# A change to a kernel

A Trainium2 kernel in Tile. Each change is traced through the code before it is run; then its result is given, and at the end why.

## The inputs

From the reference program:

~~~python
kernel_name = 'mk_hybrid_d2_jaxref_r8_e64ec9'
~~~

The reference program's inputs, by name, type and shape:

~~~text
L0_attn_a_hidden_states: float32 [4, 1024, 128]
L0_attn_a_Wq: float32 [128, 128]
L0_attn_a_Wf: float32 [128, 128]
L0_attn_a_Wi: float32 [128, 128]
L0_attn_a_Wo: float32 [128, 128]
L0_attn_b_Wq: float32 [128, 128]
L0_attn_b_Wk: float32 [128, 128]
L0_attn_b_Wv: float32 [128, 1024]
L0_attn_b_Wo: float32 [1024, 128]
L0_ffn_gate_weight: float32 [8, 128]
L0_ffn_ln_gamma: float32 [128]
L0_ffn_ln_beta: float32 [128]
L0_ffn_wi: float32 [8, 128, 512]
L0_ffn_wo: float32 [8, 512, 128]
L0_ffn_conf_w1: float32 [64, 128]
L0_ffn_conf_b1: float32 [64]
L0_ffn_conf_w2: float32 [1, 64]
L0_ffn_conf_b2: float32 [1]
L0_ffn_comp_w: float32 [1, 128]
L0_ffn_comp_b: float32 [1]
L1_attn_a_Wq: float32 [128, 128]
L1_attn_a_bq: float32 [128]
L1_attn_a_Wk: float32 [128, 128]
L1_attn_a_bk: float32 [128]
L1_attn_a_Wv: float32 [128, 128]
L1_attn_a_bv: float32 [128]
L1_attn_a_Wo: float32 [128, 128]
L1_attn_a_bo: float32 [128]
L1_attn_b_W_attn: float32 [128, 384]
L1_attn_b_b_attn: float32 [384]
L1_attn_b_W_proj: float32 [128, 128]
L1_attn_b_b_proj: float32 [128]
L1_attn_b_temperature: float32 [1]
L1_ffn_w1_w: float32 [512, 128]
L1_ffn_w1_s: float32 [512]
L1_ffn_w2_w: float32 [512, 128]
L1_ffn_w2_s: float32 [512]
L1_ffn_h1_w: float32 [512, 512]
L1_ffn_h1_s: float32 [512]
L1_ffn_h2_w: float32 [512, 512]
L1_ffn_h2_s: float32 [512]
L1_ffn_w3_w: float32 [128, 512]
L1_ffn_w3_s: float32 [128]
~~~

## The kernel

This version passes the check below. Parts that the changes do not touch are left out, as marked.

~~~python
import math
from collections import deque
from contextlib import ExitStack, contextmanager
from functools import partial
import numpy as np
import concourse.bass as bass
import concourse.tile as tile
from concourse import mybir
from concourse._compat import with_exitstack
from concourse.masks import make_identity
F32 = mybir.dt.float32
I32 = mybir.dt.int32
# ... lines 13 to 15 left out
AX = mybir.AxisListType
P = 128
B, T = 4, 1024
NB = T // P
NT = B * NB
H = 16
DK = P // H
NE, CAP, NI = 8, 256, 512
NSLOT = NE * CAP
NH = 512
NEAR = 2 * NB + 4
EPS = 1e-5
BIG = 1e30
class Core:
    def __init__(self, ctx: ExitStack, tc: tile.TileContext):
        self.tc, self.nc = tc, tc.nc
        nc = tc.nc
        self.const = ctx.enter_context(tc.tile_pool(name="const", bufs=1))
        self.x = self.const.tile([P, NT, P], F32, name="x")
        self.ident = self.const.tile([P, P], F32, name="ident")
        make_identity(nc, self.ident)
        self.ones = self.const.tile([P, P], F32, name="ones")
        nc.gpsimd.memset(self.ones, 1.0)
        self.turn = 0
    @contextmanager
    def psum(self, name, singles, doubles):
        space = bass.MemoryType.PSUM
        with (
            self.tc.tile_pool(name=f"{name}_ps1", bufs=singles, space=space) as self.ps1,
            self.tc.tile_pool(name=f"{name}_ps2", bufs=doubles, space=space) as self.ps2,
        ):
            yield
    def bank(self):
        return self.ps1.tile([P, 512], F32, tag="bank", name="bank")
    def banks(self):
        return self.ps2.tile([P, 1024], F32, tag="banks", name="banks")
    def evacuate(self, out, in_):
        self.turn += 1
        if self.turn % 2:
            self.nc.scalar.copy(out, in_)
        else:
            self.nc.vector.tensor_copy(out, in_)
    def transpose(self, dst, srcs):
        for i in range(0, len(srcs), 4):
            part = srcs[i : i + 4]
            ps = self.bank()
            for j, src in enumerate(part):
                self.nc.tensor.transpose(ps[:, j * P : (j + 1) * P], src, self.ident)
            n = len(part) * P
            self.evacuate(dst[:, i * P : i * P + n], ps[:, :n])
# ... lines 66 to 86 left out
    def normed(self, pool, b, bufs=2):
        xn = pool.tile([P, NB, P], F32, tag="xn", name="xn", bufs=bufs)
        self.layernorm(pool, xn, self.x[:, b * NB : (b + 1) * NB, :], NB)
        xnT = pool.tile([P, T], F32, tag="xnT", name="xnT")
        self.transpose(xnT, [xn[:, t, :] for t in range(NB)])
        return xnT
    def load(self, pool, name, ap, engine=None):
        t = pool.tile(list(ap.shape), F32, tag=name, name=name)
        (engine or self.nc.sync).dma_start(t, ap)
        return t
    def add_to_x(self, t, ps):
        self.nc.vector.tensor_add(self.x[:, t, :], self.x[:, t, :], ps)
def gated_linear_attention(k: Core, wqf_d, wi_d, wo_rep_d, x_d, prepare, after):
    nc, tc = k.nc, k.tc
    scale = DK ** (-0.5)
    with tc.tile_pool(name="gla_w", bufs=1) as wp, tc.tile_pool(name="gla", bufs=2) as pool:
        for b in range(B):
# ... lines 104 to 107 left out
            if b == 0:
                wqf = k.load(wp, "gla_wqf", wqf_d, nc.scalar)
                wi = k.load(wp, "gla_wi", wi_d, nc.scalar)
                wo_rep = k.load(wp, "gla_wo", wo_rep_d, nc.scalar)
        wi_rep = wp.tile([P, DK, P], F32, name="wi_rep")
        cols = wi.rearrange("p (h j) -> p h j", j=DK)
# ... lines 114 to 118 left out
        prepare()
        following = iter(())
        for b in range(B):
            xnT = k.normed(pool, b)
            sm = pool.tile([P, NB, 2, P], F32, tag="sm", name="sm")
            for t in range(0, NB, 2):
                ps = k.bank()
# ... lines 126 to 135 left out
                nc.vector.tensor_reduce(nmax, logits, AX.X, ALU.max, negate=True)
                e = sm[:, t : t + 2].rearrange("p t g c -> p (t g) c")
                ssum = pool.tile([P, 4], F32, tag="ssum", name="ssum")
                for g in range(4):
                    nc.scalar.activation(
                        e[:, g, :], logits[:, g, :], AF.Exp, bias=nmax[:, g : g + 1],
                        accum_out=ssum[:, g : g + 1],
# ... lines 143 to 145 left out
                nc.vector.tensor_scalar_mul(rq, rq, scale)
# ... lines 147 to 154 left out
            for j in range(DK):
# ... lines 156 to 160 left out
                        rhs=xnT[:, c * 512 : (c + 1) * 512],
                        start=True,
                        stop=True,
                    )
                u = pool.tile([P, T], F32, tag="u", name="u")
                nc.vector.tensor_mul(u, kT, v)
# ... lines 167 to 173 stand in the diff
                for j in range(DK):
                    nc.tensor.matmul(
                        ps[:, :P],
                        lhsT=qs[:, j, t * P : (t + 1) * P],
                        rhs=wo_rep[:, j, :],
                        start=(j == 0),
# ... lines 180 to 185 stand in the diff
class Experts:
    def __init__(self, k: Core, pool, dram, gateT_d, gamma_d, beta_d, wi_d, wo_d):
        nc = k.nc
        self.gateT = k.load(pool, "gateT", gateT_d)
        self.gamma = k.load(pool, "gamma", gamma_d)
        self.beta = k.load(pool, "beta", beta_d)
        self.wi = pool.tile([P, NE, NI], F32, name="moe_wi")
        self.wo = pool.tile([P, NE, NI // P, P], F32, name="moe_wo")
        for e in range(0, NE, 2):
            nc.sync.dma_start(self.wi[:, e : e + 2, :], wi_d[e : e + 2].rearrange("e p i -> p e i"))
            for j in (e, e + 1):
                nc.sync.dma_start(self.wo[:, j], wo_d[j].rearrange("(c p) h -> p c h", p=P))
        self.less = pool.tile([P, NE], F32, name="less")
        nc.gpsimd.iota(
            self.less, [[1, NE]], base=-NE, channel_multiplier=0, allow_small_or_imprecise_dtypes=True
        )
        self.spare = pool.tile([P, NT], F32, name="spare")
        nc.gpsimd.iota(
            self.spare, [[P, NT]], base=NSLOT, channel_multiplier=1, allow_small_or_imprecise_dtypes=True
        )
        self.before = pool.tile([P, P], F32, name="before")
        nc.gpsimd.affine_select(
            out=self.before, in_=k.ones, pattern=[[1, P]], compare_op=ALU.is_ge, fill=0.0,
            base=-1, channel_multiplier=-1,
        )
        self.carry = pool.tile([P, NE, NB], F32, name="carry")
        nc.gpsimd.memset(self.carry, 1.0)
        nc.gpsimd.memset(self.carry[:, :, 0:1], 0.0)
        self.taken = pool.tile([P, NE], F32, name="taken")
        self.weight = pool.tile([P, NT], F32, name="weight")
        self.slot = pool.tile([P, NT], I32, name="slot")
        self.slots = dram.tile([NSLOT + NT * P, P], F32, name="slots")
        self.sent = []
        self.answers = [dram.tile([NSLOT, P], F32, name=f"answers{i}") for i in range(2)]
        zero = pool.tile([P, P], F32, name="zero")
        nc.gpsimd.memset(zero, 0.0)
        for i in range(NSLOT // P):
            nc.scalar.dma_start(self.slots[i * P : (i + 1) * P, :], zero)
def dispatch(k: Core, m: Experts, pool, name, b, tags):
# ... lines 225 to 227 left out
    shape = [P, NB, NE]
    def tile_of(name, shape=(P, NB), dtype=F32):
        return pool.tile(list(shape), dtype, tag=f"d_{name}", name=f"d_{name}", bufs=1)
# ... lines 231 to 238 left out
    yield
# ... lines 240 to 258 left out
    yield
    z = pool.tile([P, NB, P], F32, tag=tags[0], name="z", bufs=1)
    for to, i in ((z, 1), (x, 0)):
        for t in range(NB):
            nc.scalar.activation(
                to[:, t, :], x[:, t, :], AF.Identity, bias=shift[:, i, t : t + 1], scale=r[:, i, t : t + 1]
            )
        yield
    zT = pool.tile([P, T], F32, tag=tags[1], name="zT", bufs=1)
    for i in range(0, NB, 4):
        ps = k.bank()
        for j in range(4):
            nc.tensor.transpose(ps[:, j * P : (j + 1) * P], z[:, i + j, :], k.ident)
        nc.scalar.activation(zT[:, i * P : (i + 4) * P], ps, AF.Identity, bias=m.beta, scale=m.gamma)
    yield
    lg_ps = k.bank()
    for t in range(NB):
        nc.tensor.matmul(
            lg_ps[:, t * NE : (t + 1) * NE], lhsT=zT[:, t * P : (t + 1) * P], rhs=m.gateT,
            start=True, stop=True,
        )
    lg = tile_of("lg", shape)
    nc.vector.tensor_copy(lg, lg_ps[:, : NB * NE].rearrange("p (t e) -> p t e", e=NE))
    top = tile_of("top")
    nc.vector.tensor_reduce(top, lg, AX.X, ALU.max)
    top_b = top.unsqueeze(2).to_broadcast(shape)
    less_b = m.less.unsqueeze(1).to_broadcast(shape)
    onehot = tile_of("onehot", shape)
# ... lines 287 to 289 left out
    nc.vector.tensor_reduce(who, onehot, AX.X, ALU.min)
    nc.vector.tensor_tensor(onehot, less_b, who.unsqueeze(2).to_broadcast(shape), ALU.is_equal)
    nc.vector.tensor_tensor(lg, lg, top_b, ALU.subtract)
    nc.scalar.activation(lg, lg, AF.Exp)
    yield
    flat = onehot.rearrange("p t e -> p (t e)")
    ps = k.bank()
    n = NB * NE
    nc.tensor.matmul(ps[:, :n], lhsT=m.before, rhs=flat, start=True, stop=True)
    nc.tensor.matmul(ps[:, n : 2 * n], lhsT=k.ones, rhs=flat, start=True, stop=True)
    by_expert = ps[:, : 2 * n].rearrange("p (i t e) -> p i e t", i=2, e=NE)
    counts = tile_of("counts", [P, 2, NE, NB])
    nc.vector.tensor_copy(counts, by_expert)
    weight = m.weight[:, cut]
    nc.vector.tensor_reduce(weight, lg, AX.X, ALU.add)
    nc.vector.reciprocal(weight, weight)
    ranks = tile_of("ranks", [P, NE, NB])
# ... lines 307 to 313 left out
    yield
# ... lines 315 to 317 left out
    nc.vector.tensor_reduce(rank, ranks.rearrange("p e t -> p t e"), AX.X, ALU.add)
# ... lines 319 to 322 left out
    nc.vector.tensor_scalar(base, who, float(NE), float(CAP), ALU.add, ALU.mult)
# ... lines 324 to 329 left out
    to_i = pool.tile([P, NB], I32, tag="d_to_i", name="d_to_i", bufs=2)
# ... lines 331 to 334 left out
    yield
    for t in range(NB):
# ... lines 337 to 341 left out
        )
        k.tc.declare_no_dep(sent.ins, group=f"sent_{name}", reason="rows of their own")
        m.sent.append(sent.ins.name)
        k.tc.add_to_no_dep_group(f"sent_{name}", sent.ins)
        if t % 4 == 3:
            yield
def experts(k: Core, m: Experts, which, pool):
    nc, x = k.nc, k.x
    answers = m.answers[which]
    for e in range(NE):
        rows = slice(e * CAP, (e + 1) * CAP)
        given = pool.tile([P, CAP // P, P], F32, tag="given", name="given", bufs=NE)
        load = nc.sync.dma_start(given, m.slots[rows, :].rearrange("(a p) f -> p a f", p=P))
        for name in m.sent:
            k.tc.add_manual_dep(
                load.ins, name,
                mybir.DependencyInfo(mybir.DependencyClass.Sync, mybir.DependencyReason.DATA),
            )
        ps = k.bank()
        for a in range(CAP // P):
            nc.tensor.transpose(ps[:, a * P : (a + 1) * P], given[:, a, :], k.ident)
        givenT = pool.tile([P, CAP], F32, tag="givenT", name="givenT")
        nc.vector.tensor_scalar(givenT, ps[:, :CAP], m.gamma, m.beta, ALU.mult, ALU.add)
        hps = k.banks()
        for c in range(NI // P):
            nc.tensor.matmul(
                hps[:, c * CAP : (c + 1) * CAP],
                lhsT=m.wi[:, e, c * P : (c + 1) * P],
                rhs=givenT,
                start=True,
                stop=True,
            )
        hid = pool.tile([P, NI // P, CAP], F32, tag="hid", name="hid")
        nc.scalar.activation(hid.rearrange("p c s -> p (c s)"), hps, AF.Gelu)
        ops = k.bank()
        for a in range(CAP // P):
            for c in range(NI // P):
                nc.tensor.matmul(
                    ops[:, a * P : (a + 1) * P],
                    lhsT=hid[:, c, a * P : (a + 1) * P],
                    rhs=m.wo[:, e, c, :],
                    start=(c == 0),
                    stop=(c == NI // P - 1),
                )
        answer = pool.tile([P, CAP // P, P], F32, tag="answer", name="answer")
        nc.vector.tensor_copy(answer.rearrange("p a f -> p (a f)"), ops[:, :CAP])
        nc.scalar.dma_start(answers[rows, :].rearrange("(a p) f -> p a f", p=P), answer)
    for t in range(NT):
        got = pool.tile([P, P], F32, tag="got", name="got", bufs=4)
        nc.gpsimd.indirect_dma_start(
# ... lines 392 to 399 left out
class Pairs:
    def __init__(self, k: Core, pool, dram, name, held, near):
        nc = k.nc
        self.k, self.name, self.at, self.held = k, name, near, held
        self.rows = 62
        self.q = [pool.tile([P, T], F32R, name=f"{name}_q{i}") for i in range(held)]
        self.k_ = [pool.tile([P, T], F32R, name=f"{name}_k{i}") for i in range(held)]
        for t in self.q:
            nc.gpsimd.memset(t.bitcast(F32), 0.0)
        for t in self.k_:
            nc.gpsimd.memset(t.bitcast(F32), 1.0)
        full = pool.tile([P, 2, P], F32, name="full")
        nc.gpsimd.memset(full, 0.0)
        nc.gpsimd.tensor_copy(full[:, 0, :], k.ident)
        nc.gpsimd.affine_select(
            out=full[:, 1, :], in_=full[:, 1, :], pattern=[[1, P]], compare_op=ALU.is_ge,
            fill=-BIG, base=0, channel_multiplier=-1,
        )
        self.mask = pool.tile([P, 512], F32, name="mask")
        nc.gpsimd.memset(self.mask, 0.0)
        nc.gpsimd.affine_select(
            out=self.mask, in_=self.mask, pattern=[[-1, 512]], compare_op=ALU.is_ge, fill=-BIG,
            base=512 - P, channel_multiplier=1,
        )
        low = pool.tile([P, 2, P], F32R, name="low")
        nc.gpsimd.tensor_copy(low, full)
        self.halves = pool.tile([P, 2, 2, P], F32R, name="halves")
        for g in range(2):
            for a in range(2):
                nc.scalar.dma_start(
                    self.halves.bitcast(F32)[64 * g : 64 * g + 64, a, :, :],
                    low.bitcast(F32)[64 * a : 64 * a + 64, :, :],
                )
        self.images = [
            [dram.tile([H, DK, 4, T], F32, name=f"{name}_{s}{i}") for s in "qk"] for i in range(2)
        ]
    def lay_out(self, b, which, hi, lo):
        rows = self.images[b % 2][which].rearrange("h d a t -> (h d) a t")
        for a in range(4):
            part = (lo if a >= 2 else hi) if which == 0 else (lo if a % 2 else hi)
            self.k.nc.sync.dma_start(rows[:, a, :], part.bitcast(F32))
    def load(self, n):
        b, p = divmod(n, H // 2)
        for which, tiles in ((0, self.q), (1, self.k_)):
            for g in range(2):
                at = 64 * g + self.at
                self.k.nc.sync.dma_start(
                    tiles[n % self.held].bitcast(F32)[at : at + 4 * DK, :],
                    self.images[b % 2][which][2 * p + g].rearrange("d a t -> (d a) t"),
                )
# ... lines 450 to 455 left out
    def hide(self, ps, g):
        for a in range(2):
            part = self.halves[64 * g : 64 * g + 64, a]
            self.k.nc.tensor.matmul(
                ps, lhsT=part[:, 0, :], rhs=part[:, 1, :], start=False, stop=(a == 1),
                skip_group_check=True,
            )
    def maxima(self, n, pool, steps):
        k, nc = self.k, self.k.nc
        nm = pool.tile([P, 2, 2, NB], F32, tag="nm", name="nm", bufs=3)
        for i, c in steps:
            cols = min(512, (i + 1) * P - 512 * c)
            for g in range(2):
                ps = k.bank()
# ... lines 470 to 480 left out
                else:
                    nc.vector.tensor_reduce(to, ps[:, :cols], AX.X, ALU.max, negate=True)
            yield
        nc.vector.tensor_tensor(nm[:, 0, :, 4:], nm[:, 0, :, 4:], nm[:, 1, :, 4:], ALU.min)
        def finish():
            ps = k.bank()
            nc.tensor.transpose(ps[:16, :P], nm[:, 0].rearrange("p g i -> p (g i)"), k.ident)
            hi = pool.tile([16, P], F32R, tag="nm_hi", name="nm_hi")
            nc.scalar.copy(hi, ps[:16, :P])
            lo = pool.tile([16, P], F32R, tag="nm_lo", name="nm_lo")
            nc.vector.tensor_sub(lo, ps[:16, :P], hi.bitcast(F32))
            for g in range(2):
                for r, part in enumerate((hi, lo)):
                    at = 64 * g + self.rows + r
                    nc.sync.dma_start(
                        self.q[n % self.held].bitcast(F32)[at : at + 1, :].rearrange("o (i c) -> o i c", c=P),
                        part.bitcast(F32)[g * NB : (g + 1) * NB, :],
                    )
# ... lines 499 to 505 stand in the diff
    def all_maxima():
        finish = None
        for n in range(count):
            pieces = maxima(n)
            next(pieces)
            yield
            if finish is not None:
                finish()
            finish = yield from pieces
        finish()
    ahead = all_maxima()
    later = deque()
# ... lines 518 to 523 stand in the diff
    for _ in range(len(BY_QUERY) * 3):
        next(ahead, None)
    late = None
    for first in range(0, count, 2):
        if first % per == 2 and first // per + 1 < B:
            prologue(first // per + 1)
        for n in (first + 4, first + 5):
            if n < count:
                pairs.load(n)
        for c, j in BY_KEY:
# ... lines 534 to 536 left out
            for i in range(2):
                n = first + i
                ps = ps_e.tile([P, 2, 512], F32, tag="scores", name="scores")
                for g in range(2):
                    pairs.product(
# ... lines 542 to 544 left out
                if j >= 4 * c:
                    for g in range(2):
                        pairs.hide(ps[:, g, :P], g)
                tag = "e_first" if hold and j == 0 else "e"
                e = work.tile([P, 2, 512], F32, tag=tag, name=tag)
                nc.scalar.activation(e[:, :, :w], ps[:, :, :w], AF.Exp, scale=scale)
                es.append(e)
                next(ahead, None)
# ... lines 553 to 562 stand in the diff
    dv = 64
    space = bass.MemoryType.PSUM
    with (
        tc.tile_pool(name="ca", bufs=1) as one,
        tc.tile_pool(name="ca_s", bufs=2) as two,
        tc.tile_pool(name="ca_e", bufs=4) as work,
        tc.tile_pool(name="ca_ps", bufs=4, space=space) as k.ps1,
        tc.tile_pool(name="ca_pse", bufs=1, space=space) as ps_e,
        tc.tile_pool(name="ca_pso", bufs=1, space=space) as ps_o,
    ):
# ... lines 573 to 575 left out
        wo = k.load(one, "ca_wo", wo_d)
        normal = {}
        def prologue(b):
            xnT = k.normed(two, b, 1)
            normal[b] = xnT
            for which, w in enumerate((wq, wk)):
                hi = two.tile([P, T], F32R, tag="hi", name="hi", bufs=1)
                lo = two.tile([P, T], F32R, tag="lo", name="lo", bufs=1)
                for c in range(2):
                    cut = slice(c * 512, (c + 1) * 512)
                    ps = k.bank()
                    nc.tensor.matmul(ps, lhsT=w, rhs=xnT[:, cut], start=True, stop=True)
                    nc.scalar.copy(hi[:, cut], ps)
                    nc.vector.tensor_sub(lo[:, cut], ps, hi[:, cut].bitcast(F32))
                pairs.lay_out(b, which, hi, lo)
            if b == 0:
                for piece in values(b, 0):
                    piece()
        held = {}
        def values(b, r):
            v = two.tile([P, NB, 4, dv], F32, tag="v", name="v")
            held[b, r] = v
            def piece(t):
                ps = k.bank()
                for i in range(2):
                    nc.tensor.matmul(
                        ps[:, i * 256 : (i + 1) * 256],
                        lhsT=normal[b][:, (t + i) * P : (t + i + 1) * P],
                        rhs=wv[:, r * 256 : (r + 1) * 256],
                        start=True, stop=True,
                    )
                nc.scalar.copy(v[:, t : t + 2].rearrange("p t h d -> p (t h d)"), ps)
            return [partial(piece, t) for t in range(0, NB, 2)]
        def project(b, r, c, ctxt):
            acc = held["acc", c]
            ps = k.bank()
            for i in range(2):
                nc.tensor.matmul(ps, lhsT=wo[:, r, i, :], rhs=ctxt[:, i, :], start=(i == 0), stop=(i == 1))
# ... lines 614 to 616 left out
                nc.vector.tensor_add(acc, acc, ps)
        def add(b, c):
            ps = k.bank()
            for t in range(4):
                cut = slice(t * P, (t + 1) * P)
                nc.tensor.transpose(ps[:, cut], held["acc", c][:, cut], k.ident)
# ... lines 623 to 628 stand in the diff
                held["o"] = [ps_o.tile([P, 512], F32, tag=f"o{i}", name=f"o{i}") for i in range(2)]
                held["e"] = es
                if r == 0:
                    held["acc", c] = two.tile([P, 512], F32, tag=f"acc{c}", name=f"acc{c}", bufs=1)
            outs, v = held["o"], held[b, r]
            total = held["e"]
            end = j == 4 * c + 3
            if end:
                raw = two.tile([P, 3, 512], F32, tag="raw", name="raw", bufs=1)
# ... lines 638 to 645 left out
            def first():
                product(0)
                if end:
                    nc.scalar.copy(raw[:, 0, :], outs[0])
            def second():
# ... lines 651 to 655 left out
                if c == 0 and j == 0:
                    nb, nr = divmod(b * 4 + r + 1, 4)
                    if nb < B:
                        return values(nb, nr)
                if not end:
                    return
                nc.scalar.copy(raw[:, 1, :], outs[1])
                def sums():
                    ps = k.bank()
# ... lines 665 to 669 left out
                    nc.scalar.copy(raw[:, 2, :], ps)
                def invert(t):
                    part = raw[:, 2, t * P : (t + 1) * P]
                    nc.vector.reciprocal(part, part)
                ctxt = two.tile([P, 2, 512], F32, tag="ctx", name="ctx")
                def scaled():
                    for i in range(2):
                        nc.gpsimd.tensor_mul(ctxt[:, i, :], raw[:, i, :], raw[:, 2, :])
                todo = [sums, *(partial(invert, t) for t in range(4)), scaled, lambda: None]
                todo.append(partial(project, b, r, c, ctxt))
# ... lines 680 to 692 stand in the diff
    with tc.tile_pool(name="aa_rows", bufs=2) as pool:
        krows = pool.tile([P, T], F32, tag="rows", name="krows")
        nc.scalar.dma_start(krows[:NEAR, :], krows_d)
        krows_r = pool.tile([P, T], F32R, tag="rows_r", name="krows_r")
        nc.gpsimd.tensor_copy(krows_r[:NEAR, :], krows[:NEAR, :])
        for h in range(H):
            at = 64 * (h % 2)
            nc.sync.dma_start(
                pairs.k_[h // 2].bitcast(F32)[at : at + NEAR, :], krows_r.bitcast(F32)[:NEAR, :]
            )
        for h in range(0, H, 4):
# ... lines 704 to 707 left out
            for i in range(4):
                at = 64 * (i % 2)
                nc.sync.dma_start(
                    pairs.q[(h + i) // 2].bitcast(F32)[at : at + NEAR, :],
                    qrows_r.bitcast(F32)[i * NEAR : (i + 1) * NEAR, :],
                )
def alibi_attention(k: Core, pairs: Pairs, wq_d, wk_d, wv_d, bq_d, bk_d, bv_d, wo_d, bo_d, temp_d):
    nc, tc = k.nc, k.tc
    space = bass.MemoryType.PSUM
    with (
        tc.tile_pool(name="aa", bufs=1) as one,
        tc.tile_pool(name="aa_s", bufs=2) as two,
        tc.tile_pool(name="aa_e", bufs=4) as work,
        tc.tile_pool(name="aa_ps", bufs=3, space=space) as k.ps1,
        tc.tile_pool(name="aa_pse", bufs=2, space=space) as ps_e,
        tc.tile_pool(name="aa_pso", bufs=1, space=space) as ps_o,
    ):
# ... lines 725 to 730 left out
        wo = k.load(one, "aa_wo", wo_d)
        bo = k.load(one, "aa_bo", bo_d)
        scale = k.load(one, "aa_scale", temp_d.partition_broadcast(P))
        nc.vector.reciprocal(scale, scale)
        nc.vector.tensor_scalar_mul(scale, scale, 1.0 / math.sqrt(DK))
        ps = k.bank()
        nc.tensor.matmul(ps[:1, :P], lhsT=bv, rhs=wo, start=True, stop=True)
# ... lines 738 to 742 left out
        def prologue(b):
            xnT = k.normed(two, b, 1)
            for which, (w, bias) in enumerate(((wq, bq), (wk, bk))):
                hi = two.tile([P, T], F32R, tag="hi", name="hi", bufs=1)
                lo = two.tile([P, T], F32R, tag="lo", name="lo", bufs=1)
                for c in range(2):
                    cut = slice(c * 512, (c + 1) * 512)
                    ps = k.bank()
                    nc.tensor.matmul(ps, lhsT=w, rhs=xnT[:, cut], start=True, stop=True)
                    val = two.tile([P, 512], F32, tag="val", name="val")
                    if which == 0:
                        nc.vector.tensor_scalar(val, ps, bias, scale, ALU.add, ALU.mult)
                    else:
                        nc.vector.tensor_scalar(val, ps, bias, None, ALU.add)
                    nc.scalar.copy(hi[:, cut], val)
                    nc.gpsimd.tensor_sub(lo[:, cut], val, hi[:, cut].bitcast(F32))
                pairs.lay_out(b, which, hi, lo)
            v = vs[b % 2]
            for t in range(0, NB, 4):
                ps = k.bank()
# ... lines 763 to 767 left out
                nc.scalar.copy(
                    v[:, t : t + 4, :, :DK], ps.rearrange("p (t h d) -> p t h d", t=4, d=DK)
                )
        held = {}
        def consume(b, r, c, j, es):
            skip = max(j - 4 * c, 0) * P
            end = j == 4 * c + 3
            if j == 0:
                held["o"] = ps_o.tile([P, 512], F32, tag="o", name="o")
                if r == 0:
                    held["ctx", c] = two.tile([P, 4, H, DK], F32, tag="ctx", name="ctx")
            o, ctxt, v = held["o"], held["ctx", c], vs[b % 2]
            if end:
                o_sb = two.tile([P, 512], F32, tag="o_sb", name="o_sb")
            def second():
# ... lines 783 to 791 left out
                nc.scalar.copy(o_sb, o)
                def divide():
                    ps = k.bank()
                    for i in range(4):
                        cut = slice(i * P, (i + 1) * P)
                        nc.tensor.transpose(ps[:, cut], o_sb[:, cut], k.ident)
                    got = ps.rearrange("p (t h d) -> p t h d", t=4, d=32)
                    sums = two.tile([P, 4, 4], F32, tag="sums", name="sums")
# ... lines 800 to 805 left out
                cT = two.tile([P, 512], F32, tag="cT", name="cT") if r == 3 else None
                def turn():
                    k.transpose(cT, [ctxt[:, i].rearrange("p h d -> p (h d)") for i in range(4)])
                def project():
                    ps = k.bank()
                    for i in range(4):
                        out = ps[:, i * P : (i + 1) * P]
                        nc.tensor.matmul(out, lhsT=cT[:, i * P : (i + 1) * P], rhs=wo, start=True, stop=False)
                        nc.tensor.matmul(out, lhsT=k.ones[0:1, :], rhs=bo, start=False, stop=True)
                    at = b * NB + 4 * c
                    rows = k.x[:, at : at + 4, :].rearrange("p t d -> p (t d)")
                    nc.vector.tensor_add(rows, rows, ps)
                wait = lambda: None
                return [wait, divide] + ([wait, turn, wait, project] if r == 3 else [])
# ... lines 820 to 826 stand in the diff
        self.k = k
        self.wq = k.load(pool, "ra_wq", wq_d)
        self.wqs = k.load(pool, "ra_wqs", wqs_d)
        self.wkkv = k.load(pool, "ra_wkkv", wkkv_d)
        self.bq = k.load(pool, "ra_bq", bq_d)
        self.bqs = k.load(pool, "ra_bqs", bqs_d)
        self.bkkv = k.load(pool, "ra_bkkv", bkkv_d)
        self.wo = k.load(pool, "ra_wo", wo_d)
        self.bo = k.load(pool, "ra_bo", bo_d.partition_broadcast(P))
        self.cosT = k.load(pool, "ra_cosT", cosT_d, k.nc.scalar)
        self.sinT = k.load(pool, "ra_sinT", sinT_d, k.nc.scalar)
        self.cos = k.load(pool, "ra_cos", cos_d, k.nc.scalar)
        self.sin = k.load(pool, "ra_sin", sin_d, k.nc.scalar)
        self.block = k.load(pool, "ra_block", block_d, k.nc.scalar)
    def pieces(self, pool, b):
        k, nc = self.k, self.k.nc
        x = k.x[:, b * NB : (b + 1) * NB, :]
        xn = pool.tile([P, NB, P], F32, tag="ra_xn", name="ra_xn", bufs=1)
        for i in range(0, NB, 4):
            k.layernorm(pool, xn[:, i : i + 4, :], x[:, i : i + 4, :], 4)
            yield
        nc.gpsimd.tensor_add(x, x, self.bo.to_broadcast([P, NB, P]))
        xnT = pool.tile([P, T], F32, tag="ra_xnT", name="ra_xnT", bufs=1)
        k.transpose(xnT, [xn[:, t, :] for t in range(NB)])
        yield
        qT = pool.tile([P, T], F32, tag="ra_qT", name="ra_qT", bufs=1)
        for c in range(2):
            cut = slice(c * 512, (c + 1) * 512)
            ps = k.banks()
            for i, w in enumerate((self.wq, self.wqs)):
# ... lines 857 to 867 left out
            yield
        kk = pool.tile([P, NB, P], F32, tag="ra_kk", name="ra_kk", bufs=1)
        v = pool.tile([P, NB, P], F32, tag="ra_v", name="ra_v", bufs=1)
        for t in range(NB):
            ps = k.bank()
# ... lines 873 to 879 left out
            nc.scalar.copy(v[:, t, :], ps[:, 2 * P : 3 * P])
            nc.gpsimd.tensor_add(kk[:, t, :], kk[:, t, :], ks)
            if t % 4 == 3:
                yield
        ps = k.bank()
# ... lines 885 to 890 left out
        yield
        ps = k.bank()
        nc.tensor.matmul(ps[:, :P], lhsT=vk, rhs=self.wo, start=True, stop=True)
        kvo = pool.tile([P, P], F32, tag="ra_kvo", name="ra_kvo", bufs=1)
        k.evacuate(kvo, ps[:, :P])
        yield
        for i in range(0, NB, 4):
            ps = k.bank()
            for t in range(4):
                nc.tensor.matmul(
                    ps[:, t * P : (t + 1) * P], lhsT=qT[:, (i + t) * P : (i + t + 1) * P], rhs=kvo,
                    start=True, stop=True,
                )
            rows = x[:, i : i + 4, :].rearrange("p t d -> p (t d)")
# ... lines 905 to 939 stand in the diff
            for name, ap in self.weights_d.items()
# ... lines 941 to 947 stand in the diff
def dense_parts(k: Core, f: Dense, name, exact, before, out_d):
    nc, tc = k.nc, k.tc
    nc_h = NH // P
    n_parts = 2 if exact else 1
    kind = F32R if exact else F32
    with tc.tile_pool(name=f"ff_{name}{n_parts}", bufs=2) as pool, tc.tile_pool(name=f"ff_{name}{n_parts}w", bufs=1) as wp:
        w = f.short if exact else f.load(k, wp)
        def parts(tag, shape, bufs):
            return [
                pool.tile(shape, kind, tag=f"{tag}{i}", name=f"{tag}{i}", bufs=bufs) for i in range(n_parts)
            ]
        normal = {}
        def norm(b):
            xn = pool.tile([P, NB, P], F32, tag="xn", name="xn", bufs=1)
            for i in range(0, NB, 4):
                k.layernorm(pool, xn[:, i : i + 4, :], k.x[:, b * NB + i : b * NB + i + 4, :], 4)
                yield
            to = parts("xnT", [P, T], 1)
            for i in range(0, NB, 4):
                ps = k.bank()
                for j in range(4):
                    nc.tensor.transpose(ps[:, j * P : (j + 1) * P], xn[:, i + j, :], k.ident)
                split([t[:, i * P : (i + 4) * P] for t in to], ps)
            normal[b] = to
            yield
        def split(to, value, pool_does=False):
            if pool_does:
                nc.gpsimd.tensor_copy(to[0], value)
            else:
                nc.scalar.copy(to[0], value)
            if exact:
                (nc.gpsimd if pool_does else nc.vector).tensor_sub(to[1], value, to[0].bitcast(F32))
        def product(ps, weights, inputs):
            steps = [(c, i) for c in range(len(inputs)) for i in range(n_parts)]
            for s, (c, i) in enumerate(steps):
                nc.tensor.matmul(
                    ps, lhsT=weights[:, c, :], rhs=inputs[c][i], start=(s == 0), stop=(s == len(steps) - 1)
                )
        def lot(n):
            b, half = divmod(n, 2)
            following = norm(b + 1) if half and b + 1 < B else iter(())
            if n == 0:
                for _ in norm(0):
                    pass
            cut = slice(half * 512, (half + 1) * 512)
            h = parts("h", [P, nc_h, 512], 3)
            for o in range(nc_h):
                ps = k.banks()
                for i, which in enumerate(("w1", "w2")):
# ... lines 997 to 1002 left out
                nc.scalar.activation(gate, ps[:, :512], AF.Silu, scale=f.s1[:, o : o + 1])
# ... lines 1004 to 1009 left out
            next(following, None)
            yield
            for which, s in (("h1", f.t1), ("h2", f.t2)):
                nxt = parts("h", [P, nc_h, 512], 3)
                for o in range(nc_h):
                    ps = k.bank()
# ... lines 1016 to 1019 left out
                    hi = nxt[0][:, o, :]
                    val = pool.tile([P, 512], F32, tag="val", name="val") if exact else hi
                    nc.scalar.activation(val, ps, AF.Gelu, scale=s[:, o : o + 1])
                    if exact:
                        if o % 2:
                            nc.gpsimd.tensor_copy(hi, val)
                        else:
                            nc.scalar.activation(hi, ps, AF.Gelu, scale=s[:, o : o + 1])
                        nc.vector.tensor_sub(nxt[1][:, o, :], val, hi.bitcast(F32))
                h = nxt
                next(following, None)
                yield
            ps = k.bank()
            product(ps, w["w3"], [[t[:, c, :] for t in h] for c in range(nc_h)])
            y = pool.tile([P, 512], F32, tag="y", name="y")
            nc.scalar.activation(y, ps, AF.Copy, scale=f.s3)
            yield
            ps = k.bank()
            for t in range(4):
                nc.tensor.transpose(ps[:, t * P : (t + 1) * P], y[:, t * P : (t + 1) * P], k.ident)
# ... lines 1040 to 1048 left out
            yield
        def all_before():
            for b in range(B):
                yield from before(pool, b)
        ahead = all_before() if before else iter(())
        for _ in range(16):
            next(ahead, None)
        lots = [lot(n) for n in range(2 * B)]
        for tick in range(5 * B + 2):
            for lane in range(2):
                n, stage = divmod(tick - 2 * lane, 5)
                if 0 <= n < B:
                    next(lots[2 * n + lane])
                next(ahead, None)
@with_exitstack
def kernel_body(ctx: ExitStack, tc: tile.TileContext, a: dict, out: bass.AP):
    k = Core(ctx, tc)
# ... lines 1066 to 1079 stand in the diff
            with k.psum("moe0", 4, 2), tc.tile_pool(name="moe0", bufs=2) as pool:
                experts(k, m[0], 0, pool)
            causal_attention(
                k, pairs, a["ca_wq"], a["ca_wk"], a["ca_wv"], a["ca_wo"],
                lambda pool, b: dispatch(k, m[0], pool, "1", b, ("xn", "hi")),
            )
# ... lines 1086 to 1092 stand in the diff
        with tc.tile_pool(name="aa_pairs", bufs=1) as rows:
            pairs = Pairs(k, rows, dram, "aa", H // 2, NEAR)
            alibi_rows(k, pairs, a["aa_qrows"], a["aa_krows"])
# ... lines 1096 to 1102 stand in the diff
]
_ALIBI = [
    "aa_wq", "aa_wk", "aa_wv", "aa_bq", "aa_bk", "aa_bv", "aa_wo", "aa_bo", "aa_temp",
]
def _split(v):
    v = np.asarray(v, np.float32)
    hi = ((v.view(np.uint32) + np.uint32(0x800)) & np.uint32(0xFFFFF000)).view(np.float32)
    return hi, (v - hi).astype(np.float32)
# ... lines 1111 to 1124 left out
def _swapped(w):
    return w.reshape(*w.shape[:-1], -1, 2)[..., ::-1].reshape(w.shape)
# ... lines 1127 to 1134 left out
def _layout(i):
# ... lines 1136 to 1140 left out
    wo = i["L0_attn_a_Wo"].reshape(H, 1, DK, P)
    qrows, krows = _alibi_rows()
    a = {
        "x": i["L0_attn_a_hidden_states"],
        "gla_wqf": np.concatenate([i["L0_attn_a_Wq"], i["L0_attn_a_Wf"]], axis=1),
        "gla_wi": i["L0_attn_a_Wi"],
        "gla_wo": np.broadcast_to(wo, (H, DK, DK, P)).reshape(P, DK, P),
# ... lines 1148 to 1150 left out
        "moe_wi": i["L0_ffn_wi"],
        "moe_wo": i["L0_ffn_wo"],
# ... lines 1153 to 1180 left out
        "ff_w1": i["L1_ffn_w1_w"].T,
        "ff_s1": _columns(i["L1_ffn_w1_s"]),
        "ff_w2": i["L1_ffn_w2_w"].T,
        "ff_s2": _columns(i["L1_ffn_w2_s"]),
        "ff_h1": i["L1_ffn_h1_w"].T,
        "ff_t1": _columns(i["L1_ffn_h1_s"]),
        "ff_h2": i["L1_ffn_h2_w"].T,
        "ff_t2": _columns(i["L1_ffn_h2_s"]),
        "ff_w3": i["L1_ffn_w3_w"].T,
        "ff_s3": i["L1_ffn_w3_s"][:, None],
    }
    return {n: np.ascontiguousarray(v) for n, v in a.items()}
def kernel(**inputs):
    import concourse.bacc as bacc
    from concourse.bass_utils import run_bass_kernel_spmd
    laid = _layout({n: np.asarray(v) for n, v in inputs.items()})
    nc = bacc.Bacc("TRN2", target_bir_lowering=False, num_devices=1)
    arrays, args = {}, {}
    for name, v in laid.items():
        arrays[f"in_{name}_dram"] = v
        args[name] = nc.dram_tensor(
            f"in_{name}_dram", v.shape, mybir.dt.from_np(v.dtype), kind="ExternalInput"
# ... lines 1203 to 1208 left out
~~~

## The check

Each version is built for the chip and then run in the instruction-level simulator with its race detector on. The run must end, and the outputs must be finite and agree with the reference within bounds. A version can fail by a data race, a semaphore race, a deadlock, NaN or inf, wrong values, a read of memory that it has not written, or a refusal by the build. The simulator fills memory that was never written with NaN and refuses most reads of bytes that still belong to an earlier tile. Tile gives a tile its slot at its first write; tiles of one tag take their slots in the order in which the code first writes them, while other ready work may be reordered; a deadlock over slots is found when the kernel is built.

## Change 1, to the kernel above

~~~diff
--- before.py
+++ after.py
@@ -167,7 +167,7 @@
                 s = pool.tile([P, T], F32, tag="s", name="s")
                 nc.vector.tensor_tensor_scan(s, aT, u, 0.0, ALU.mult, ALU.add)
                 nc.gpsimd.tensor_mul(qs[:, j, :], qT, s)
-                for _ in range(2):
+                for _ in range(3):
                     next(following, None)
             for t in range(NB):
                 ps = k.bank()
@@ -180,6 +180,8 @@
                         stop=(j == DK - 1),
                     )
                 k.add_to_x(b * NB + t, ps[:, :P])
+            for _ in following:
+                pass
             following = after(pool, b)
         for _ in following:
             pass
@@ -499,7 +501,7 @@
         return finish
 BY_QUERY = [(i, c) for i in range(NB) for c in range(i // 4 + 1)]
 BY_KEY = [(c, j) for c in range(2) for j in range(4 * c + 4)]
-def softmax_attention(k: Core, pairs: Pairs, work, ps_e, scale, maxima, prologue, consume, hold):
+def softmax_attention(k: Core, pairs: Pairs, work, ps_e, scale, maxima, prologue, consume, hold, beside):
     nc = k.nc
     per = H // 2
     count = B * per
@@ -518,6 +520,7 @@
     def some(n=1):
         for _ in range(min(n, len(later))):
             later.popleft()()
+    turn = 0
     prologue(0)
     for n in range(4):
         pairs.load(n)
@@ -553,10 +556,15 @@
                 if late is not None:
                     later.extend(late[i]() or ())
                 some()
+                turn += 1
+                if beside and turn % 3 == 0:
+                    beside.popleft()()
             late = consume(first // per, first % per // 2, c, j, es)
     for part in late:
         later.extend(part() or ())
     some(len(later))
+    while beside:
+        beside.popleft()()
     next(ahead, None)
 def causal_attention(k: Core, pairs: Pairs, wq_d, wk_d, wv_d, wo_d, after):
     nc, tc = k.nc, k.tc
@@ -623,6 +631,10 @@
             at = b * NB + 4 * c
             rows = k.x[:, at : at + 4, :].rearrange("p t d -> p (t d)")
             nc.vector.tensor_add(rows, rows, ps)
+        beside = deque()
+        def follow(b):
+            pieces = after(two, b)
+            beside.extend([lambda: None, *([lambda: next(pieces, None)] * 12)])
         def consume(b, r, c, j, es):
             skip = max(j - 4 * c, 0) * P
             if j == 0:
@@ -680,13 +692,12 @@
                 if r == 3:
                     todo.append(partial(add, b, c))
                     if c:
-                        pieces = after(two, b)
-                        todo += [lambda: None, *([lambda: next(pieces, None)] * 12)]
+                        todo.append(partial(follow, b))
                 return todo
             return first, second
         softmax_attention(
             k, pairs, work, ps_e, 1.0 / math.sqrt(DK), partial(pairs.maxima, pool=two, steps=BY_QUERY),
-            prologue, consume, True,
+            prologue, consume, True, beside,
         )
 def alibi_rows(k: Core, pairs: Pairs, qrows_d, krows_d):
     nc, tc = k.nc, k.tc
@@ -820,7 +831,7 @@
             return lambda: None, second
         softmax_attention(
             k, pairs, work, ps_e, 1.0, partial(pairs.maxima, pool=two, steps=BY_QUERY), prologue, consume,
-            False,
+            False, deque(),
         )
 class Rotary:
     def __init__(self, k: Core, pool, wq_d, bq_d, wqs_d, bqs_d, wkkv_d, bkkv_d, wo_d, bo_d, cosT_d, sinT_d, cos_d, sin_d, block_d):
@@ -905,35 +916,47 @@
             nc.vector.tensor_add(rows, rows, ps)
         yield
 class Dense:
-    def __init__(self, k: Core, pool, w1_d, s1_d, w2_d, s2_d, h1_d, t1_d, h2_d, t2_d, w3_d, s3_d):
+    def __init__(self, k: Core, weights_d):
+        self.inexact = k.const.tile([1, 1], I32, name="inexact")
+        self.weights_d = dict(zip(("w1", "w2", "h1", "h2", "w3"), weights_d))
+    def look(self, k: Core, pool):
         nc = k.nc
-        self.weights_d = {"w1": w1_d, "w2": w2_d, "h1": h1_d, "h2": h2_d, "w3": w3_d}
+        found = pool.tile([P, 16], F32, name="ff_found", bufs=1)
+        nc.gpsimd.memset(found, 0.0)
+        parts = [ap.rearrange("(c p) o -> c p o", p=P)[c] for ap in self.weights_d.values()
+                 for c in range(ap.shape[0] // P)]
+        for i, part in enumerate(parts):
+            n = part.shape[1]
+            w = pool.tile([P, 512], F32, tag="ff_look", name="ff_look")
+            nc.sync.dma_start(w[:, :n], part)
+            short = pool.tile([P, 512], F32R, tag="ff_short", name="ff_short")
+            nc.scalar.copy(short[:, :n], w[:, :n])
+            nc.gpsimd.tensor_sub(w[:, :n], w[:, :n], short.bitcast(F32)[:, :n])
+            nc.scalar.activation(
+                short.bitcast(F32)[:, :n], w[:, :n], AF.Abs, accum_out=found[:, i : i + 1]
+            )
+            yield
+        each = pool.tile([P, 1], F32, name="ff_each", bufs=1)
+        nc.vector.tensor_reduce(each, found, AX.X, ALU.max)
+        ps = k.bank()
+        nc.tensor.transpose(ps[:1, :P], each, k.ident)
+        some = pool.tile([1, 1], F32, name="ff_some", bufs=1)
+        nc.vector.tensor_reduce(some, ps[:1, :P], AX.X, ALU.max)
+        nc.vector.tensor_scalar(some, some, 0.0, None, ALU.is_gt)
+        nc.vector.tensor_copy(self.inexact, some)
+        yield
+    def ready(self, k: Core, pool, loads, s1_d, s2_d, t1_d, t2_d, s3_d):
         self.s1 = k.load(pool, "ff_s1", s1_d)
         self.s2 = k.load(pool, "ff_s2", s2_d)
         self.t1 = k.load(pool, "ff_t1", t1_d)
         self.t2 = k.load(pool, "ff_t2", t2_d)
         self.s3 = k.load(pool, "ff_s3", s3_d)
-        self.inexact = pool.tile([1, 1], I32, name="inexact")
         self.short = {}
-        with k.psum("ff", 1, 1), k.tc.tile_pool(name="ff_look", bufs=1) as look:
-            found = look.tile([P, 16], F32, name="ff_found")
-            nc.vector.memset(found, 0.0)
-            i = 0
-            for name, w in self.load(k, look).items():
-                short = pool.tile(list(w.shape), F32R, name=f"ff_{name}s")
-                self.short[name] = short
-                for c in range(w.shape[1]):
-                    nc.scalar.copy(short[:, c, :], w[:, c, :])
-                    nc.vector.tensor_tensor(w[:, c, :], w[:, c, :], short.bitcast(F32)[:, c, :], ALU.not_equal)
-                    nc.vector.tensor_reduce(found[:, i : i + 1], w[:, c, :], AX.X, ALU.max)
-                    i += 1
-            each = look.tile([P, 1], F32, name="ff_each")
-            nc.vector.tensor_reduce(each, found, AX.X, ALU.max)
-            ps = k.bank()
-            nc.tensor.transpose(ps[:1, :P], each, k.ident)
-            some = look.tile([1, 1], F32, name="ff_some")
-            nc.vector.tensor_reduce(some, ps[:1, :P], AX.X, ALU.max)
-            nc.vector.tensor_copy(self.inexact, some)
+        for name, w in self.load(k, loads).items():
+            short = pool.tile(list(w.shape), F32R, name=f"ff_{name}s")
+            self.short[name] = short
+            for c in range(w.shape[1]):
+                k.nc.scalar.copy(short[:, c, :], w[:, c, :])
     def load(self, k: Core, pool):
         return {
             name: k.load(pool, f"ff_{name}", ap.rearrange("(c p) o -> p c o", p=P))
@@ -941,7 +964,7 @@
         }
 def dense_layer(k: Core, f: Dense, name, before=None, out_d=None):
     flag = k.nc.values_load(f.inexact[0:1, 0:1], min_val=0, max_val=1)
-    with k.tc.If(flag == 0) as whole:
+    with k.tc.If(flag > 0) as whole:
         dense_parts(k, f, name, True, before, out_d)
     with whole.Else():
         dense_parts(k, f, name, False, before, out_d)
@@ -1066,14 +1089,18 @@
     dram = ctx.enter_context(tc.tile_pool(name="dram", bufs=1, space=bass.MemoryType.DRAM))
     with tc.tile_pool(name="moe_w", bufs=1) as wp:
         m = []
+        f = Dense(k, [a[n] for n in _DENSE])
+        def beside_gla(pool, b):
+            yield from dispatch(k, m[0], pool, "0", b, ("d_z", "d_zT"))
+            if b == 0:
+                yield from f.look(k, pool)
         def prepare():
             m.append(
                 Experts(k, wp, dram, a["gateT"], a["gamma"], a["beta"], a["moe_wi"], a["moe_wo"])
             )
         with k.psum("first", 4, 2):
             gated_linear_attention(
-                k, a["gla_wqf"], a["gla_wi"], a["gla_wo"], a["x"], prepare,
-                lambda pool, b: dispatch(k, m[0], pool, "0", b, ("d_z", "d_zT")),
+                k, a["gla_wqf"], a["gla_wi"], a["gla_wo"], a["x"], prepare, beside_gla,
             )
         with tc.tile_pool(name="ca_pairs", bufs=1) as rows:
             pairs = Pairs(k, rows, dram, "ca", 6, 1)
@@ -1086,7 +1113,8 @@
         with k.psum("moe1", 4, 2), tc.tile_pool(name="moe1", bufs=2) as pool:
             experts(k, m[0], 1, pool)
     with tc.tile_pool(name="ff_w", bufs=1) as wp:
-        f = Dense(k, wp, *(a[n] for n in _DENSE))
+        with tc.tile_pool(name="ff_load", bufs=1) as loads:
+            f.ready(k, wp, loads, *(a[n] for n in _SCALES))
         with k.psum("third", 4, 2), tc.tile_pool(name="ra", bufs=1) as pool:
             rotary = Rotary(k, pool, *(a[n] for n in _ROTARY))
             dense_layer(k, f, "0", rotary.pieces)
@@ -1096,7 +1124,8 @@
             alibi_attention(k, pairs, *(a[n] for n in _ALIBI))
         with k.psum("fourth", 4, 2):
             dense_layer(k, f, "1", None, out)
-_DENSE = ["ff_w1", "ff_s1", "ff_w2", "ff_s2", "ff_h1", "ff_t1", "ff_h2", "ff_t2", "ff_w3", "ff_s3"]
+_DENSE = ["ff_w1", "ff_w2", "ff_h1", "ff_h2", "ff_w3"]
+_SCALES = ["ff_s1", "ff_s2", "ff_t1", "ff_t2", "ff_s3"]
 _ROTARY = [
     "ra_wq", "ra_bq", "ra_wqs", "ra_bqs", "ra_wkkv", "ra_bkkv", "ra_wo", "ra_bo",
     "ra_cosT", "ra_sinT", "ra_cos", "ra_sin", "ra_block",
~~~

### Trace

1. The hunks in order:
   - GLA: `range(2)` becomes `range(3)`, and `following` is drained after each batch.
   - `softmax_attention`: new argument `beside`, a counter `turn`, one `beside` piece popped every third turn, and a drain at the end.
   - `causal_attention`: `follow(b)` moves the dispatch pieces from `later` to `beside`. Pool `two`, tags "xn" and "hi", banks in `k.ps1`.
   - `alibi_attention` passes an empty `deque()`.
   - `Dense`: `look` (tags ff_look, ff_short; tiles ff_found, ff_each, ff_some; one bank), `ready`, and `inexact` in `k.const`.
   - `dense_layer`: `flag == 0` becomes `flag > 0`.
   - `kernel_body`: `beside_gla`, pool ff_load, and the lists `_DENSE` and `_SCALES`.

2. GLA counts. `for j in range(DK)` has 8 trips, so 24 `next` calls replace 16. The printed `dispatch` has ten yields: two early, two in the z/x loop, one after zT, one after `AF.Exp`, one after ranks, one before the sends, two in the send loop. `look` adds one yield per part plus one. The drain finishes whatever is left before `following = after(pool, b)`. Tags there are "d_z" and "d_zT", which differ from "xn", so `normed` does not compete. This place closes at the drain.

3. Are all columns of `found` in range and written? The parts count is `ap.shape[0] // P`: w1 and w2 take P input rows, so 1 each, while h1, h2 and w3 have NH = 512 rows, so 4 each. That totals 14, below 16. `nc.gpsimd.memset(found, 0.0)` writes the two unused columns. `w[:, :n]` and `short[:, :n]` are written by the DMA and the ScalarE copy before they are read. The GpSimd subtraction has only SBUF operands. The bank is read by VectorE, which may read PSUM. `self.inexact` lives in `k.const`, so it outlives the GLA pool, and its write precedes `values_load` in `dense_layer`. Closed.

4. `alibi_attention`: `if beside and ...` is false for an empty deque, and `while beside` ends at once. `causal_attention` defines `beside` before `consume` and passes the same object. Closed by those lines.

5. `beside` moves dispatch in time. Dispatch writes `z = pool.tile([P, NB, P], F32, tag=tags[0], name="z", bufs=1)` with `tags[0]` = "xn" in pool `two`. The prologue calls `k.normed(two, b, 1)`, which writes a tile of the same tag "xn" with one slot. Can a prologue now fall between z's write and z's last read? A count of turns answers it.

6. `per` is 8, `count` is 32. BY_KEY has 4 + 8 = 12 entries, times two values of i, so 24 turns for each `first` and 96 per batch. Turns are numbered by the value after `turn += 1`. `first` = 8 covers 97 to 120, and `first` = 10 begins at 121. At `first` = 10, `first % per == 2` and 10 // 8 + 1 = 2 < 4, so `prologue(2)` is written between turns 120 and 121.

7. Batch 0 ends at r = 3, c = 1, j = 7, the last entry of `first` = 6, and its `late` runs one entry later. Is `later` empty by then? The todo of (r = 3, c = 0) arrives at turn 82 with sums, four inverts, scaled, an empty piece, project and add: nine items, gone by turn 90. Then `late[1]` at turn 98 returns the todo with ten items, the tenth being `partial(follow, b)`. One pop a turn from 98 gives sums at 98, inverts at 99 to 102, scaled 103, empty 104, project 105, add 106, follow 107. The four `values` pieces that arrive at turn 100 queue behind it.

8. `follow` fills `beside` with one empty piece and 12 `next` pieces. Pops fall on multiples of 3:
   - 108: the empty piece.
   - 111: next 1, to the first yield.
   - 114: next 2, to the second yield.
   - 117: next 3, which makes z and writes all eight z blocks, then yields.
   - 120: next 4, which writes x.
   - `prologue(2)` is written here.
   - 123: next 5, which holds `nc.tensor.transpose(ps[:, j * P : (j + 1) * P], z[:, i + j, :], k.ident)`, reads of z.

   So the prologue sits exactly between z's write and its reads. In the old code next 5 ran in the same 24 turns: the follow items started at about turn 107 and went one per turn, so zT came at about 112 and the last piece by about 119.

9. Could left-out lines shift this? Lines 231 to 238 and 240 to 258 are not printed. One hidden yield would put z at turn 120, still before the prologue. Two before z would be needed to move it past. Nothing printed suggests them.

10. What does the builder face? The prologue's xn cannot take the single "xn" slot until z is released, and z is released after the transposes of next 5. Those transposes write a "bank" tile. The prologue's `self.transpose(xnT, ...)` also takes "bank" tiles, earlier in the code, and tiles of one tag are first written in code order. Hence:
    - next 5's bank waits for the prologue's bank to be first written;
    - the prologue's bank waits for xn, which its transpose reads;
    - xn waits for z's release;
    - z's release waits for next 5's transposes.

    That is a closed cycle. Reordering of other ready work cannot break it, since each link is a slot, a tag order or data. More banks would not help, as order within the tag is what binds.

11. Is the other tag involved too? zT carries "hi" and is written after the prologue's two `hi` tiles, each of which needs xnT. It adds a second route of the same kind: zT's slot waits on the prologue.

12. Does it repeat? 96 is a multiple of 3, so batch 1 meets `prologue(3)` at the same phase. Batches 2 and 3 have no later prologue.

13. `flag > 0` swaps the two paths. `inexact` is 1 when a weight differs from its rounded copy, and the exact path uses `f.short`. With inexact weights that path would drop the remainder, while with exact ones the F32 path is right but takes other weights from `f.load`. Whether the values leave the bounds depends on inputs not printed. This is met only on execution, after the build.

14. Weighing: the slot cycle around tag "xn" is certain on every schedule if the left-out lines hold no two extra yields, and it is met at build. The swapped flag ranks behind it as a possible value fault. The forecast is a deadlock over slots.

Verdict before the run: it deadlocks (chance of passing: 6 in 100).

### Result

The version deadlocked.

~~~text
DeadlockException: Deadlock detected!
Tile xn_5781 (needed by I-5810, InstTensorScalarPtr from kernel.py::84) is waiting for a slot of tag 'xn' (without tag= or offset=, a tile's tag is its name) of pool 'ca_s' (bufs=1); all of that tag's slots are held by z_5694.
Tile scores_6134 (needed by I-6135, InstMatmult from kernel.py::457) is waiting for a slot of tag 'scores' (without tag= or offset=, a tile's tag is its name) of pool 'ca_pse' (bufs=1); all of that tag's slots are held by scores_6102.
Tile e_first_6105 (needed by I-6106, InstActivation from kernel.py::553) is waiting for a slot of tag 'e_first' (without tag= or offset=, a tile's tag is its name) of pool 'ca_e' (bufs=4); all of that tag's slots are held by e_first_5356, e_first_5376, e_first_5874, e_first_5898.
Tile raw_6101 (needed by I-6117, InstTensorCopy from kernel.py::661) is waiting for a slot of tag 'raw' (without tag= or offset=, a tile's tag is its name) of pool 'ca_s' (bufs=1); all of that tag's slots are held by raw_5780.
If the tiles on a line above must be live at the same time, raise bufs= for their tag or give some of them another tag.
  line 1234, in kernel: with tile.TileContext(nc) as tc:
~~~

## Trying a fix

Steps 8 and 10 found it: `xn_5781` of `prologue(2)` waits for the only "xn" slot, held by `z_5694`, whose transposes come later. The repair must finish dispatch, `zT` included, before a prologue. Step 13's reversed test, `flag > 0`, is mended too.

~~~diff
--- before.py
+++ after.py
@@ -530,4 +530,6 @@
     for first in range(0, count, 2):
         if first % per == 2 and first // per + 1 < B:
+            while beside:
+                beside.popleft()()
             prologue(first // per + 1)
         for n in (first + 4, first + 5):
@@ -965,5 +967,5 @@
 def dense_layer(k: Core, f: Dense, name, before=None, out_d=None):
     flag = k.nc.values_load(f.inexact[0:1, 0:1], min_val=0, max_val=1)
-    with k.tc.If(flag > 0) as whole:
+    with k.tc.If(flag == 0) as whole:
         dense_parts(k, f, name, True, before, out_d)
     with whole.Else():
~~~

At turn 107 `follow` has filled `beside`, so the drain after turn 120 writes every read of `z` and `zT` before `prologue(2)`; batch 1 and `prologue(3)` match. The pieces keep no bank across a yield, so a burst adds no slot cycle. With `flag == 0`, rounded weights serve only when they are exact. The SBUF room for the tiles of `look` in the GLA pool and the unprinted lines remain a modest risk. Chance of passing: 85 in 100.

The patched version passed the check.

The run confirms that the deadlock over slots is gone; the patched version was not run on a chip. It cures the fault, but the drain before `prologue(2)` writes eight of batch 0's 13 pieces at once, giving up their spacing. "must finish dispatch" is too strong: tags of their own for z and zT in the `dispatch` call are another place, if SBUF has the room. `flag == 0` was not tested alone, and the branch taken is not shown.

## Why change 1 failed

Tile's rules decide: a slot is taken at first write, and tiles of one tag are first written in code order. So the holder of a tag's only slot must have no reader left behind the next writer of that tag when that reader writes a bank that comes in order after a bank that depends on the waiting tile. Before change 1, `todo` ran all dispatch pieces one per turn, the last at 119, ahead of the prologue.

On a chip. The build stops while the instructions are being ordered, so no program exists and nothing reaches a chip.

The trace in hindsight. The forecast was right. Steps 6 to 8 decided it by placing z at turn 117, the prologue after 120 and the first reads at 123; step 10 closed the cycle. Step 7 has a false count: "nine items, gone by turn 90". Four `values` pieces from turn 76 still stood ahead, in turns 82 to 85, so the nine items ran from 86 to 94. The queue is still empty at 98, so turn 107 stands. Step 9 rested on left-out lines; the result shows z written before the prologue, as it guessed. Step 12's repeat was not seen in the failing run. Step 13's doubt about `flag > 0`: the patched version restores `flag == 0`.

To carry over. When pieces of a generator are spread over more turns, recount which tiles are still live when other code writes a tag whose slots they fill. Then check whether the holder's last read needs a tile of another tag that comes, in code order, after a tile of that tag which depends on the waiting writer.
